# A change to a kernel

A Trainium2 kernel in raw Bass. Each change is traced through the code before it is run; then its result is given, and at the end why.

## The inputs

From the reference program:

~~~python
kernel_name = 'mk_gnn_preln_d2_gnn_r32_3b72fb'
~~~

The reference program's inputs, by name, type and shape:

~~~text
x: float32 [3125, 32]
src: int32 [103125]
dst: int32 [103125]
edge_attr_4: float32 [103125, 4]
edge_attr_8: float32 [103125, 8]
L0_gnn_W1: float32 [8, 64]
L0_gnn_b1: float32 [64]
L0_gnn_W2: float32 [64, 64]
L0_gnn_b2: float32 [64]
L0_gnn_W3: float32 [64, 256]
L0_gnn_b3: float32 [256]
L0_gnn_Ws: float32 [8, 8]
L0_gnn_Wv: float32 [8, 8]
~~~

## The kernel

This version passes the check below. Parts that the changes do not touch are left out, as marked.

~~~python
from contextlib import ExitStack
import concourse.bass as bass
from concourse import mybir
F32 = mybir.dt.float32
BF16 = mybir.dt.bfloat16
FP16 = mybir.dt.float16
I32 = mybir.dt.int32
ALU = mybir.AluOpType
ACT = mybir.ActivationFunctionType
X = mybir.AxisListType.X
P = 128
N, F, E = 3125, 32, 103125
MUL, HR, NB = 8, 64, 8
NTP = 4 * MUL * MUL
TG = 8
TH = TG // 2
GROUPS = 102
TILES = GROUPS * TG
BLOCKS = -(-N // P)
LAST = N - (BLOCKS - 1) * P
WT = 8
WG = 64
US = MUL + 1
VEC = 3 * US * MUL
MV = VEC + MUL
KEYS = BLOCKS * WT
COLS = BLOCKS * P
ACOLS = 3136
# ... lines 29 to 35 stand in the diff
C_VEC = C_MSG / 3.0 ** 0.5
C_SELF = MUL ** -0.5
def build(nc, x, src, dst, first, sh, rad, w1, w2, w3, bias12, b3, wself, perm, ident, spread, out):
    h_table = nc.dram_tensor("h_table", (COLS, F), F32, kind="Internal").ap()
    msg_table = nc.dram_tensor("msg_table", (GROUPS, P, TG * F), F32, kind="Internal").ap()
    ctx = ExitStack()
    with ctx:
        def sb(name, shape, dt):
            return ctx.enter_context(nc.sbuf_tensor(name, shape, dt))
        def sem(name):
            return ctx.enter_context(nc.semaphore(name))
        ps = ctx.enter_context(nc.psum_tensor("ps", [P, 8, 512], F32))
# ... lines 48 to 50 left out
        agg_ps = ps[0:WG, 7, 0:MV]
        turn_ps = ps[0:F, 7, 256:256 + WG]
        counts = sb("counts", [P, BLOCKS, ACOLS], FP16)
        packed = sb("packed", [P, COLS], F32)
        agg_t = packed[0:F, :]
        rad_sb = packed[32:32 + 2 * NB, 0:2048].rearrange("p (s n) -> p s n", s=4)
        w1_sb = packed[32:32 + 2 * NB, 2048:2048 + P]
# ... lines 58 to 63 stand in the diff
        w3_sb = sb("w3_sb", [P, NTP], F32)
        b12_sb = sb("b12_sb", [P, 2], F32)
        b3_rows = sb("b3_rows", [P, NTP], BF16)
        ones_bf = sb("ones_bf", [P, P], BF16)
        wself_sb = sb("wself_sb", [F, F], F32)
        perm_sb = sb("perm_sb", [F, F], F32)
        iota_a = sb("iota_a", [P, P], FP16)
# ... lines 71 to 79 left out
        hot = sb("hot", [P, TH * P + TH * KEYS + TG * WG], F32)
# ... lines 81 to 83 left out
        work = sb("work", [P, TH * 192 + TG * MV], F32)
        prod_s = work[:, 0:TH * 192].rearrange("p (t n) -> p t n", t=TH)
        terms = work[:, TH * 192:].rearrange("p (t n) -> p t n", t=TG)
        vec_terms = terms[:, :, 0:VEC].rearrange("p t (i n) -> p t i n", i=3)
        t01 = sb("t01", [P, TH, MUL], F32)
        agg_sb = sb("agg_sb", [WG, F], F32)
        ident_w = sb("ident_w", [WG, WG], F32)
        stage = sb("stage", [P, 2, 2, KEYS], FP16)
# ... lines 92 to 97 stand in the diff
        scratch_f = carve(early, 4 * TILES, TILES)
        x_in, h_in, xc_in, sq_in = (nodes(carve(early, 5 * TILES + k * NF, NF)) for k in range(4))
        free = counts[:, 0:EARLY, :].rearrange("p a b -> p (a b)").bitcast(F32)
        iota_all = free[:, 0:ACOLS]
        oh_all = free[:, ACOLS:3 * ACOLS].rearrange("p (s n) -> p s n", s=2)
        rows = free[:, 3 * ACOLS:3 * ACOLS + 4 * TG * (F + 1)].rearrange("p (s t f) -> p s t f", s=4, t=TG)
# ... lines 104 to 117 stand in the diff
        s_iota = sem("s_iota")
        s_b3 = sem("s_b3")
        s_b3rows = sem("s_b3rows")
        s_htab = sem("s_htab")
        s_ht = sem("s_ht")
        s_htc = sem("s_htc")
        s_self = sem("s_self")
        s_selfc = sem("s_selfc")
        s_rad = [sem(f"s_rad{k}") for k in range(4)]
        s_sh = [sem(f"s_sh{k}") for k in range(4)]
        s_gather = [sem(f"s_gather{k}") for k in range(4)]
        s_idx = [sem(f"s_idx{k}") for k in range(4)]
        s_dot = sem("s_dot")
        s_prep = sem("s_prep")
        s_l1, s_y1, s_l2, s_y2 = sem("s_l1"), sem("s_y1"), sem("s_l2"), sem("s_y2")
        s_tpw, s_prod, s_sum, s_msg, s_whole = sem("s_tpw"), sem("s_prod"), sem("s_sum"), sem("s_msg"), sem("s_whole")
        s_cur, s_dist, s_lane, s_key, s_place = sem("s_cur"), sem("s_dist"), sem("s_lane"), sem("s_key"), sem("s_place")
        s_addc = sem("s_addc")
# ... lines 136 to 142 stand in the diff
        s_ready, s_all, s_scat, s_scats, s_sumst, s_spread = (sem("s_ready"), sem("s_all"), sem("s_scat"), sem("s_scats"),
                                                              sem("s_sumst"), sem("s_spread"))
        s_rows = [sem(f"s_rows{k}") for k in range(4)]
        s_grows = [sem(f"s_grows{k}") for k in range(4)]
        s_layer0, s_cleared, s_alliota = sem("s_layer0"), sem("s_cleared"), sem("s_alliota")
# ... lines 148 to 155 stand in the diff
                for k in range(1, 5):
                    step(4 * i + k, k % 4, i + 1 + k // 4, False, False)
            step(GROUPS - 1, 1, (GROUPS - 2) // 4 + 1, False, True)
        def dense(eng):
            eng.wait_ge(s_dense, 1)
            return nc.values_load(dense_sb[0:1, 0:1], engines=[eng.engine], min_val=0, max_val=1,
                                  skip_runtime_bounds_check_because="a comparison's result")
        def general(eng):
            return 1 - dense(eng)
# ... lines 165 to 173 left out
        def _(sp):
            full = BLOCKS - 1
            sp.wait_ge(s_init, 1)
            sp.dma_start(x_in[:, 0:full, :], x[0:full * P, :].rearrange("(b p) f -> p b f", p=P)).then_inc(s_x, 16)
            sp.dma_start(x_in[0:LAST, full, :], x[full * P:N, :]).then_inc(s_x, 16)
            sp.dma_start(ident_sb, ident).then_inc(s_in, 16)
            sp.dma_start(ident_w[:, :], ident[0:WG, 0:WG]).then_inc(s_in, 16)
            for to, fr in ((w1_sb, w1), (w2_sb[:, :], w2), (w3_sb[:, :], w3), (b12_sb[:, :], bias12),
                           (wself_sb[:, :], wself), (perm_sb[:, :], perm)):
                sp.dma_start(to, fr).then_inc(s_in, 16)
# ... lines 184 to 193 left out
            sp.dma_start(h_table.rearrange("(b p) f -> p b f", p=P), h_in).then_inc(s_htab, 16)
# ... lines 195 to 210 left out
            loads(GROUPS - 5, 1, 1, False, True)
            with sp.If(general(sp)):
                sp.wait_ge(s_stored, 16 * GROUPS)
                sp.wait_ge(s_ready, 1)
                def fetch(g, slot, use, first_step, last):
                    if not first_step:
# ... lines 217 to 244 stand in the diff
                pool.sem_inc(s_go, 1)
                for t in range(TG):
                    nc.gpsimd.indirect_dma_start(
                        h_src[:, slot % 2, t, :], None, h_table,
                        bass.IndirectOffsetOnAxis(ap=idx_sb[:, slot, t:t + 1], axis=0)).then_inc(s_gather[slot], 16)
            def prepare(g, slot, use, first_step, last):
                if not last:
# ... lines 252 to 254 left out
                pool.wait_ge(s_gather[slot], 16 * TG * use)
                pool.wait_ge(s_sh[slot], 16 * use)
# ... lines 257 to 263 left out
                nc.gpsimd.tensor_tensor(both, hv, sh1.unsqueeze(3).to_broadcast((P, TG, 3, MUL)), ALU.mult).then_inc(s_dot, 1)
# ... lines 265 to 267 left out
                nc.gpsimd.tensor_tensor(lhs_s[:, slot % 2, :, 8:16], both[:, :, 0, :], both[:, :, 1, :], ALU.add).then_inc(s_dot, 1)
                pool.wait_ge(s_dot, 3 * g + 2)
                nc.gpsimd.tensor_tensor(lhs_s[:, slot % 2, :, 8:16], lhs_s[:, slot % 2, :, 8:16], both[:, :, 2, :], ALU.add).then_inc(s_dot, 1)
                pool.wait_ge(s_dot, 3 * g + 3)
                nc.gpsimd.tensor_tensor(both, hv, sh0.unsqueeze(3).to_broadcast((P, TG, 3, MUL)), ALU.mult).then_inc(s_prep, 1)
# ... lines 273 to 278 stand in the diff
                    if not first_step:
                        pool.wait_ge(s_scats, TILES + TG * g - 3 * TG)
                    nc.gpsimd.tensor_copy(idx_sb[:, slot, :], src_all[:, bass.ds(g * TG, TG)]).then_inc(s_fetch, 1)
                    pool.wait_ge(s_fetch, g + 1)
                    pool.sem_inc(s_go, 1)
# ... lines 284 to 288 left out
        @block.tensor
        def _(pe):
            pe.wait_ge(s_in, 16 * 10)
# ... lines 292 to 305 stand in the diff
            def layer1(g, slot, use):
                pe.wait_ge(s_rad[slot], 16 * use)
                pe.wait_ge(s_y2, g)
                nc.tensor.matmul(mlp_ps, w1_sb, rad_sb[:, slot, :], start=True, stop=True).then_inc(s_l1, 1)
            def layer2(g, slot):
                pe.wait_ge(s_y1, g + 1)
                nc.tensor.matmul(mlp_ps, w2_sb[:, :], y2[:, slot % 2, :], start=True, stop=True).then_inc(s_l2, 1)
            def weights(g, slot, half, first_step):
                pe.wait_ge(s_y2, g + 1)
                if not first_step:
                    pe.wait_ge(s_prod, 2 * g + half - 1)
                q = slice(64 * half, 64 * half + 64)
                for two in range(2):
                    nc.tensor.matmul(tpw_ps[:, half, two * 512:two * 512 + 512], ones_bf[q, :],
                                     b3_rows[q, :].unsqueeze(1).to_broadcast((64, 2, NTP)), start=True, stop=False)
                    for t in (2 * two, 2 * two + 1):
                        m = nc.tensor.matmul(tpw_ps[:, half, t * NTP:(t + 1) * NTP], y2[q, slot % 2, t * P:(t + 1) * P],
                                             w3_sb[q, :], start=False, stop=(t == 2 * two + 1))
                m.then_inc(s_tpw, 1)
            def count_pairs(g, half, first_step):
                pairs = (2 * half, 2 * half + 1)
                pe.wait_ge(s_lane, 2 * g + half + 1)
                pe.wait_ge(s_key, 2 * g + half + 1)
                for pair in pairs:
                    if not (first_step and pair < 2):
                        pe.wait_ge(s_stage, 4 * g + pair - 1)
                    for t in (2 * pair, 2 * pair + 1):
                        m = nc.tensor.matmul(cnt_ps[:, pair % 2, (t % 2) * KEYS:(t % 2 + 1) * KEYS],
                                             oh_a[:, half, t % TH, :], oh_k[:, half, t % TH, :], start=True, stop=True)
                    m.then_inc(s_cnt, 1)
            def aggregate(g, half):
                pe.wait_ge(s_msg, 2 * g + half + 1)
                pe.wait_ge(s_place, 2 * g + half + 1)
                if half == 0:
                    pe.wait_ge(s_aggadd, g + 1)
                for t in range(half * TH, half * TH + TH):
                    m = nc.tensor.matmul(agg_ps, oh_w[:, t, :], terms[:, t, :], start=(t == 0), stop=(t == TG - 1))
# ... lines 343 to 348 stand in the diff
                if not last:
                    layer1(g + 1, (slot + 1) % 4, use + (slot == 3))
                weights(g, slot, 1, first_step)
                if not last:
                    layer2(g + 1, (slot + 1) % 4)
            def scatter(landed, done):
                def sum_rows(g, slot, use, first_step, last):
                    pe.wait_ge(landed[slot], use * (16 if landed is s_rows else 16 * TG))
                    for t in range(TG):
                        pe.wait_ge(s_all, done + TG * g + t + 1)
                        for b in range(BANKS):
                            m = nc.tensor.matmul(ps[0:F + 1, b, 0:BANK], rows[:, slot, t, :], oh_all[:, t % 2, b * BANK:(b + 1) * BANK],
                                                 start=(first_step and t == 0), stop=(last and t == TG - 1))
                        m.then_inc(s_scats, 1)
                every_group(pe, sum_rows)
                pe.wait_ge(s_scats, done + TILES)
                pe.sem_inc(s_scat, 1)
# ... lines 366 to 386 stand in the diff
                every_group(pe, only_weights)
                pe.wait_ge(s_prod, 2 * GROUPS)
                scatter(s_rows, 0)
            pe.wait_ge(s_layer0, 1)
            for b in range(BLOCKS):
                m = nc.tensor.matmul(ps[:, b // 16, (b % 16) * F:(b % 16 + 1) * F], agg_t[:, b * P:(b + 1) * P], perm_sb[:, :],
# ... lines 393 to 432 stand in the diff
                    act.wait_ge(s_tpw, 2 * g - 2)
                nc.scalar.activation(y2[:, slot % 2, :], mlp_ps, ACT.Silu, bias=b12_sb[:, 0:1]).then_inc(s_y1, 1)
# ... lines 435 to 437 left out
            def lanes(g, slot, half, first_step):
                act.wait_ge(s_cur, g + 1)
                if not first_step:
                    act.wait_ge(s_cnt, 4 * g + 2 * half - 2)
                for k in range(TH):
                    m = nc.scalar.activation(oh_a[:, half, k, :], iota_a[:, :], ACT.Abs, scale=-1.0,
                                             bias=cur[:, slot % 2, 0, half * TH + k:half * TH + k + 1])
                m.then_inc(s_dist, 1)
                act.wait_ge(s_dist, 2 * g + half + 1)
                nc.scalar.activation(oh_a[:, half, :, :], oh_a[:, half, :, :], ACT.Relu, scale=-1.0, bias=1.0).then_inc(s_lane, 1)
            def unload(g, half, first_step):
                for pair in (2 * half, 2 * half + 1):
                    act.wait_ge(s_cnt, 4 * g + pair + 1)
                    if not (first_step and pair < 2):
# ... lines 452 to 464 stand in the diff
            def only_silu(g, slot, use, first_step, last):
                if not last:
                    silu1(g + 1, (slot + 1) % 4, first_step)
                    silu2(g + 1, (slot + 1) % 4)
                act.wait_ge(s_whole, g + 1)
# ... lines 470 to 480 stand in the diff
            def link(ins):
# ... lines 482 to 509 stand in the diff
            nc.vector.tensor_scalar(w3_sb[:, 128:NTP], w3_sb[:, 128:NTP], C_MSG, None, ALU.mult)
            nc.vector.tensor_scalar(wself_sb[:, :], wself_sb[:, :], C_SELF, None, ALU.mult)
            nc.vector.tensor_scalar(b3_f[:, 1, 0:64], b3_f[:, 0, 0:64], C_MSG, None, ALU.mult)
            nc.vector.tensor_scalar(b3_f[:, 1, 64:128], b3_f[:, 0, 64:128], C_VEC, None, ALU.mult)
            link(nc.vector.tensor_scalar(b3_f[:, 1, 128:NTP], b3_f[:, 0, 128:NTP], C_MSG, None, ALU.mult))
# ... lines 515 to 519 left out
            nc.vector.tensor_tensor(b3_parts[:, 2, :], b3_f[:, 0, :], b3_parts[:, 1, :], ALU.subtract).then_inc(s_b3, 1)
# ... lines 521 to 532 left out
            nc.vector.tensor_reduce(chk[:, 3:4], tables[:, 2:3, :], X, ALU.min)
            link(nc.vector.tensor_tensor(scratch_f[:, 0:TILES - SPAN + 1], first_bc[:, SPAN - 1:TILES],
                                         first_bc[:, 0:TILES - SPAN + 1], ALU.subtract))
            link(nc.vector.tensor_reduce(chk[:, 4:5], scratch_f[:, 0:TILES - SPAN + 1], X, ALU.min))
            for k, (op, bound) in enumerate(((ALU.is_le, WT - 1), (ALU.is_ge, 0), (ALU.is_le, WG - 1), (ALU.is_ge, 0), (ALU.is_ge, 1))):
                nc.vector.tensor_scalar(chk[:, k:k + 1], chk[:, k:k + 1], float(bound), None, op)
            link(nc.vector.memset(chk[:, 6:7], 1.0))
# ... lines 540 to 550 stand in the diff
                dve.wait_ge(s_cur, g + 1)
                if not first_step:
                    dve.wait_ge(s_cnt, 4 * g + 2 * half - 2)
                for k in range(TH):
                    t = half * TH + k
                    m = nc.vector.tensor_scalar(oh_k[:, half, k, :], iota_k[:, :], cur[:, slot % 2, 1, t:t + 1], None, ALU.is_equal)
                m.then_inc(s_key, 1)
            def places(g, slot, half, first_step):
                if not first_step:
                    dve.wait_ge(s_agg, 2 * g + half - 1)
                ts = slice(half * TH, half * TH + TH)
                nc.vector.tensor_tensor(oh_w[:, ts, :], iota_w[:, :].unsqueeze(1).to_broadcast((P, TH, WG)),
                                        cur[:, slot % 2, 2, ts].unsqueeze(2).to_broadcast((P, TH, WG)), ALU.is_equal).then_inc(s_place, 1)
            def products(g, slot, half, first_step, between):
                ts = slice(half * TH, half * TH + TH)
                w = tpw_ps[:, half, :].rearrange("p (t n) -> p t n", n=NTP)
                if half == 0:
                    dve.wait_ge(s_prep, g + 1)
                dve.wait_ge(s_tpw, 2 * g + half + 1)
                if not (first_step and half == 0):
                    dve.wait_ge(s_sum, 2 * g + half)
                nc.vector.tensor_tensor(prod_s.rearrange("p t (u w) -> p t u w", w=MUL),
                                        w[:, :, 0:192].rearrange("p t (u w) -> p t u w", w=MUL),
                                        lhs_s[:, slot % 2, ts, :].unsqueeze(3).to_broadcast((P, TH, 24, MUL)), ALU.mult)
                between(0)
                for i in range(3):
                    m = nc.vector.tensor_tensor(vec_terms[:, ts, i, 0:64].rearrange("p t (u w) -> p t u w", w=MUL),
                                                w[:, :, 192:256].rearrange("p t (u w) -> p t u w", w=MUL),
                                                lhs_v[:, slot % 2, ts, i, :].unsqueeze(3).to_broadcast((P, TH, MUL, MUL)), ALU.mult)
                    if i < 2:
                        between(i + 1)
                m.then_inc(s_prod, 1)
                between(3)
            def scalar_sums(g, half):
                ts = slice(half * TH, half * TH + TH)
                dve.wait_ge(s_prod, 2 * g + half + 1)
                nc.vector.tensor_reduce(t01[:, :, :], prod_s[:, :, 128:192].rearrange("p t (u w) -> p t w u", w=MUL), X, ALU.add).then_inc(s_t01, 1)
                nc.vector.tensor_reduce(terms[:, ts, VEC:MV], prod_s[:, :, 0:128].rearrange("p t (u w) -> p t w u", w=MUL), X, ALU.add).then_inc(s_sum, 1)
            def vector_part(g, slot, half):
                ts = slice(half * TH, half * TH + TH)
                dve.wait_ge(s_t01, 2 * g + half + 1)
                nc.vector.tensor_tensor(vec_terms[:, ts, :, 64:72], t01[:, :, :].unsqueeze(2).to_broadcast((P, TH, 3, MUL)),
                                        sh_sb[:, slot, ts, 1:4].unsqueeze(3).to_broadcast((P, TH, 3, MUL)), ALU.mult).then_inc(s_msg, 1)
            def add_count(g, t, base):
                dve.wait_ge(s_stage, 4 * g + t // 2 + 1)
                dve.wait_ge(s_addc, TG * g + t)
                to = counts[:, :, bass.ds(base, WT)]
                nc.vector.tensor_tensor(to, to, stage[:, t // 2 % 2, t % 2, :].rearrange("p (b w) -> p b w", w=WT), ALU.add).then_inc(s_addc, 1)
            def reduce_aggregate(g):
                dve.wait_ge(s_agg, 2 * g + 2)
                nc.vector.tensor_copy(agg_sb[:, 0:MUL], agg_ps[:, VEC:MV])
                nc.vector.tensor_reduce(agg_sb[:, MUL:F].rearrange("p (i w) -> p i w", i=3),
                                        agg_ps[:, 0:VEC].rearrange("p (i u w) -> p i w u", i=3, u=US), X, ALU.add).then_inc(s_aggred, 1)
            def add_aggregate(g, base):
                dve.wait_ge(s_turn, g + 1)
                dve.wait_ge(s_aggadd, g + 1)
                to = agg_t[:, bass.ds(base, WG)]
                nc.vector.tensor_tensor(to, to, turn_ps, ALU.add).then_inc(s_aggadd, 1)
            def bases_of(tile, n):
                return nc.values_load_multi_w_load_instructions(
                    first_sb[0:1, bass.ds(tile, n)], engines=[mybir.EngineType.DVE], min_val=0, max_val=N,
                    skip_runtime_bounds_check_because="destinations are node numbers, and the padding's is N")[1]
            def nothing(k):
                pass
            def step(g, slot, use, first_step, last):
                if first_step:
                    late, now, before = nothing, bases_of(0, TH), None
# ... lines 618 to 624 stand in the diff
                        dve.wait_ge(s_place, 2 * g)
# ... lines 626 to 643 stand in the diff
                    vector_part(g, slot, half)
                dve.wait_ge(s_msg, 2 * g + 2)
# ... lines 646 to 648 left out
                nc.vector.tensor_copy(msg[:, :, 0:MUL], terms[:, :, VEC:MV])
# ... lines 650 to 652 left out
                m.then_inc(s_whole, 1)
            def all_places(done):
                def tiles(g, slot, use, first_step, last):
# ... lines 656 to 658 left out
                    for t in range(TG):
                        if not (first_step and t < 2):
                            dve.wait_ge(s_scats, done + TG * g + t - 1)
                        nc.vector.tensor_scalar(oh_all[:, t % 2, :], iota_all, cur[:, 0, 0, t:t + 1], None, ALU.is_equal).then_inc(s_all, 1)
# ... lines 663 to 672 stand in the diff
                for t in range(TH, TG):
                    add_count(GROUPS - 1, t, bases[t])
                add_aggregate(GROUPS - 1, bases[0])
                dve.wait_ge(s_aggadd, GROUPS + 1)
            with dve.Else():
                every_group(dve, only_messages)
                dve.wait_ge(s_prep, GROUPS)
                nc.vector.memset(rows[:, :, :, F:F + 1], 1.0).then_inc(s_ready, 1)
                dve.wait_ge(s_alliota, 1)
                all_places(0)
                dve.wait_ge(s_scat, 1)
                for b in range(BANKS):
                    m = nc.vector.tensor_tensor(agg_t[:, b * BANK:(b + 1) * BANK], agg_t[:, b * BANK:(b + 1) * BANK],
                                                ps[0:F, b, 0:BANK], ALU.add)
                m.then_inc(s_aggadd, 1)
                dve.wait_ge(s_aggadd, 1)
            dve.sem_inc(s_layer0, 1)
            n_fin = [0]
            def then(ins):
# ... lines 692 to 724 stand in the diff
    import concourse.bacc as bacc
    from concourse.bass_utils import run_bass_kernel_spmd
    f32, i32 = np.float32, np.int32
    padded = TILES * P
    def pad(a, fill=0):
        a = np.asarray(a)
        to = np.full((padded,) + a.shape[1:], fill, a.dtype)
# ... lines 732 to 749 left out
    wself[0:MUL, 0:MUL] = L0_gnn_Ws
    perm[range(MUL), range(MUL)] = 1
    for i in range(3):
        wself[MUL + i:F:3, MUL + i * MUL:MUL + (i + 1) * MUL] = L0_gnn_Wv
# ... lines 754 to 760 stand in the diff
        "perm": perm, "ident": np.eye(P, dtype=f32), "spread": spread,
    }
    nc = bacc.Bacc("TRN2", target_bir_lowering=False, num_devices=1)
    args = [nc.dram_tensor(n, a.shape, mybir.dt.from_np(a.dtype), kind="ExternalInput").ap() for n, a in arrays.items()]
    out = nc.dram_tensor("out_0", (N, F), F32, kind="ExternalOutput").ap()
    build(nc, *args, out)
    return run_bass_kernel_spmd(nc, [arrays], core_ids=[0]).results[0]["out_0"]
~~~

## The check

Each version is built for the chip and then run in the instruction-level simulator with its race detector on. The run must end, and the outputs must be finite and agree with the reference within bounds. A version can fail by a data race, a semaphore race, a deadlock, NaN or inf, wrong values, a read of memory that it has not written, or a refusal by the build. The simulator fills memory that was never written with NaN and refuses most reads of bytes that still belong to an earlier tile.

## Change 1, to the kernel above

~~~diff
--- before.py
+++ after.py
@@ -29,7 +29,11 @@
 NF = BLOCKS * F
 SPAN = 16
 BANKS, BANK = 7, ACOLS // 7
-PARTS = 3 * F + 1
+PARTS = 2 * F + 1
+BB = 7
+HALF = 12
+LOW = 2048.0
+POOL_ROWS, ACT_ROWS = 9, 9
 EARLY = 19
 EPS = 1e-5
 C_MSG = (2.0 * MUL) ** -0.5 / 16.0 ** 0.5
@@ -58,6 +62,7 @@
         first_sb = packed[64:65, 0:TILES].bitcast(I32)
         tables = sb("tables", [P, 3, TILES], FP16)
         stat = sb("stat", [P, 4, BLOCKS], F32)
+        zero = sb("zero", [P, 1], F32)
         checks = sb("checks", [P, 8], F32)
         dense_sb = sb("dense_sb", [1, 1], I32)
         w2_sb = sb("w2_sb", [P, P], F32)
@@ -92,6 +97,8 @@
         early = counts[:, EARLY:BLOCKS, :].rearrange("p a b -> p (a b)").bitcast(F32)
         def carve(flat, start, n):
             return flat[:, start:start + n]
+        def cleared(first_row, end):
+            return counts[:, first_row:end, :].rearrange("p a b -> p (a b)").bitcast(F32)
         def nodes(flat):
             return flat.rearrange("p (b f) -> p b f", f=F)
         src_all, dst_all, first_bc, scratch_i = (carve(early, k * TILES, TILES).bitcast(I32) for k in range(4))
@@ -104,14 +111,17 @@
         msg = free[:, 4 * ACOLS - TG * F:4 * ACOLS].rearrange("p (t f) -> p t f", t=TG)
         sums_t = free[0:F + 1, 4 * ACOLS:5 * ACOLS]
         spread_sb = free[0:F + 1, 5 * ACOLS:5 * ACOLS + PARTS]
+        x_turned = nodes(carve(early, 5 * TILES + 4 * NF + P + 2 * NTP + 3 * NTP // 2, NF))
         ident_sb = carve(early, 5 * TILES + 4 * NF, P)
         b3_f = carve(early, 5 * TILES + 4 * NF + P, 2 * NTP)[0:1, :].rearrange("p (a n) -> p a n", a=2)
         b3_parts = carve(early, 5 * TILES + 4 * NF + P + 2 * NTP, 3 * NTP // 2)[0:1, :].bitcast(BF16).rearrange("p (a n) -> p a n", a=3)
         x_1, h_1, xc_1 = (nodes(carve(work[:, :], k * NF, NF)) for k in range(3))
         sq_1 = nodes(y2[:, :, :].rearrange("p a b -> p (a b)")[:, 0:NF])
-        parts = hot.bitcast(BF16)[:, 0:BLOCKS * PARTS].rearrange("p (b f) -> p b f", f=PARTS)
+        parts = hot.bitcast(FP16)[:, 0:BLOCKS * PARTS].rearrange("p (b f) -> p b f", f=PARTS)
         s_in = sem("s_in")
         s_x = sem("s_x")
+        s_zero = sem("s_zero")
+        s_turned = sem("s_turned")
         s_root = sem("s_root")
         s_edges = sem("s_edges")
         s_init = sem("s_init")
@@ -136,7 +146,8 @@
         s_t01 = sem("s_t01")
         s_cnt, s_stage = sem("s_cnt"), sem("s_stage")
         s_agg, s_aggred, s_turn, s_aggadd = sem("s_agg"), sem("s_aggred"), sem("s_turn"), sem("s_aggadd")
-        s_x1, s_fin, s_parts, s_mean, s_res, s_out = (sem("s_x1"), sem("s_fin"), sem("s_parts"), sem("s_mean"),
+        s_turning = sem("s_turning")
+        s_x1, s_x1c, s_fin, s_parts, s_mean, s_res, s_out = (sem("s_x1"), sem("s_x1c"), sem("s_fin"), sem("s_parts"), sem("s_mean"),
                                                       sem("s_res"), sem("s_out"))
         s_check, s_verdict, s_dense = sem("s_check"), sem("s_verdict"), sem("s_dense")
         s_stored = sem("s_stored")
@@ -148,8 +159,11 @@
         s_h1 = sem("s_h1")
         s_fetch, s_go = sem("s_fetch"), sem("s_go")
         block = ctx.enter_context(nc.Block())
+        def result_ps(b):
+            return ps[:, b // BB, (b % BB) * PARTS:(b % BB + 1) * PARTS]
         S_VAR = 7
         S_H = 13
+        S_HALF = 15
         def every_group(eng, step):
             step(0, 0, 1, True, False)
             with eng.Fori(0, (GROUPS - 2) // 4) as i:
@@ -217,28 +231,23 @@
                         sp.wait_ge(s_scats, TG * g - 3 * TG)
                     sp.dma_start(rows[:, slot, :, 0:F], msg_table[bass.ds(g, 1), :, :].rearrange("a p (t f) -> (a p) t f", f=F)).then_inc(s_rows[slot], 16)
                 fetch_groups(sp, fetch)
-            sp.wait_ge(s_layer0, 1)
-            sp.dma_start(x_1[:, 0:full, :], x[0:full * P, :].rearrange("(b p) f -> p b f", p=P)).then_inc(s_x, 16)
-            sp.wait_ge(s_mean, 1)
-            sp.dma_start(x_1[0:LAST, full, :], x[full * P:N, :]).then_inc(s_x, 16)
             with sp.If(general(sp)):
                 sp.dma_start(spread_sb, spread).then_inc(s_spread, 16)
-                sp.wait_ge(s_h1, 1)
+                sp.wait_ge(s_h1, 2)
                 sp.dma_start(h_table.rearrange("(b p) f -> p b f", p=P), h_1).then_inc(s_htab, 16)
-            sp.wait_ge(s_res, 1)
-            sp.dma_start(out[0:full * P, :].rearrange("(b p) f -> p b f", p=P), h_1[:, 0:full, :]).then_inc(s_out, 16)
+            for k, b in enumerate(range(0, full, BB)):
+                sp.wait_ge(s_res, k + 1)
+                n = min(BB, full - b)
+                sp.dma_start(out[b * P:(b + n) * P, :].rearrange("(b p) f -> p b f", p=P), h_1[:, b:b + n, :]).then_inc(s_out, 16)
             sp.dma_start(out[full * P:N, :], h_1[0:LAST, full, :]).then_inc(s_out, 16)
-            sp.wait_ge(s_out, 32)
+            sp.wait_ge(s_out, 16 * (-(-full // BB) + 1))
             sp.wait_ge(s_htab, 16)
         @block.gpsimd
         def _(pool):
             nc.gpsimd.iota(iota_a[:, :], pattern=[[1, P]], base=0, channel_multiplier=0, allow_small_or_imprecise_dtypes=True).then_inc(s_iota, 1)
             nc.gpsimd.iota(iota_k[:, :], pattern=[[1, KEYS]], base=0, channel_multiplier=0, allow_small_or_imprecise_dtypes=True).then_inc(s_iota, 1)
             nc.gpsimd.iota(iota_w[:, :], pattern=[[1, WG]], base=0, channel_multiplier=0, allow_small_or_imprecise_dtypes=True).then_inc(s_iota, 1)
-            pool.wait_ge(s_dense, 1)
-            with pool.If(general(pool)):
-                nc.gpsimd.iota(iota_all, pattern=[[1, ACOLS]], base=0, channel_multiplier=0,
-                               allow_small_or_imprecise_dtypes=True).then_inc(s_alliota, 1)
+            nc.gpsimd.memset(cleared(0, POOL_ROWS), 0.0).then_inc(s_cleared, 1)
             pool.wait_ge(s_htab, 16)
             def gather(slot, use):
                 pool.wait_ge(s_idx[slot], 16 * use)
@@ -273,6 +282,9 @@
             gather(0, 1)
             every_group(pool, prepare)
             with pool.If(general(pool)):
+                pool.wait_ge(s_cleared, 3)
+                nc.gpsimd.iota(iota_all, pattern=[[1, ACOLS]], base=0, channel_multiplier=0,
+                               allow_small_or_imprecise_dtypes=True).then_inc(s_alliota, 1)
                 pool.wait_ge(s_htab, 32)
                 pool.wait_ge(s_scats, TILES)
                 def regather(g, slot, use, first_step, last):
@@ -292,14 +304,19 @@
             pe.wait_ge(s_init, S_H)
             for b in range(BLOCKS):
                 m = nc.tensor.matmul(ps[0:F, b // 4, (b % 4) * P:(b % 4 + 1) * P], h_in[:, b, :], ident_sb, start=True, stop=True)
-            m.then_inc(s_ht, 1)
-            pe.wait_ge(s_htc, 1)
+                if b % 4 == 3 or b == BLOCKS - 1:
+                    m.then_inc(s_ht, 1)
             pe.wait_ge(s_init, S_H + 1)
-            for c in range(-(-COLS // 512)):
-                n = min(512, COLS - c * 512)
-                m = nc.tensor.matmul(ps[0:F, c, 0:n], wself_sb[:, :], agg_t[:, c * 512:c * 512 + n], start=True, stop=True)
-            m.then_inc(s_self, 1)
-            pe.wait_ge(s_selfc, 1)
+            pe.wait_ge(s_turned, 2)
+            for c in range(BANKS):
+                pe.wait_ge(s_htc, c + 1)
+                n = min(4, BLOCKS - 4 * c)
+                nc.tensor.matmul(ps[0:F, c, 0:n * P], wself_sb[:, :], agg_t[:, c * 512:c * 512 + n * P], start=True, stop=False)
+                for k in range(n):
+                    m = nc.tensor.matmul(ps[0:F, c, k * P:(k + 1) * P], x_turned[:, 4 * c + k, :], ident_sb,
+                                         start=False, stop=(k == n - 1))
+                m.then_inc(s_self, 1)
+            pe.wait_ge(s_selfc, BANKS)
             pe.wait_ge(s_check, 1)
             nc.tensor.matmul(ps[0:1, 7, 0:1], checks[:, 5:6], checks[:, 6:7], start=True, stop=True).then_inc(s_verdict, 1)
             pe.wait_ge(s_b3rows, 16 * 6)
@@ -343,6 +360,7 @@
                 m.then_inc(s_agg, 1)
             def turn(g):
                 pe.wait_ge(s_aggred, g + 1)
+                pe.sem_inc(s_turning, 1)
                 nc.tensor.matmul(turn_ps, agg_sb[:, :], ident_w[:, :], start=True, stop=True).then_inc(s_turn, 1)
             def only_weights(g, slot, use, first_step, last):
                 weights(g, slot, 0, first_step)
@@ -366,21 +384,23 @@
             def step(g, slot, use, first_step, last):
                 weights(g, slot, 0, first_step)
                 if not first_step:
+                    aggregate(g - 1, 0)
+                count_pairs(g, 0, first_step)
+                if not last:
+                    layer1(g + 1, (slot + 1) % 4, use + (slot == 3))
+                weights(g, slot, 1, first_step)
+                if not first_step:
                     aggregate(g - 1, 1)
-                count_pairs(g, 0, first_step)
-                if not last:
-                    layer1(g + 1, (slot + 1) % 4, use + (slot == 3))
+                if not last:
+                    layer2(g + 1, (slot + 1) % 4)
+                count_pairs(g, 1, first_step)
                 if not first_step:
                     turn(g - 1)
-                weights(g, slot, 1, first_step)
-                if not last:
-                    layer2(g + 1, (slot + 1) % 4)
-                aggregate(g, 0)
-                count_pairs(g, 1, first_step)
             layer1(0, 0, 1)
             layer2(0, 0)
             with pe.If(dense(pe)):
                 every_group(pe, step)
+                aggregate(GROUPS - 1, 0)
                 aggregate(GROUPS - 1, 1)
                 turn(GROUPS - 1)
             with pe.Else():
@@ -393,40 +413,56 @@
                                      start=True, stop=True)
             m.then_inc(s_x1, 1)
             with pe.If(dense(pe)):
-                pe.wait_ge(s_parts, 1)
-                for b in range(BLOCKS):
-                    cols = min(P, ACOLS - b * P)
-                    for k in range(BLOCKS):
-                        m = nc.tensor.matmul(ps[0:cols, b // 5, (b % 5) * PARTS:(b % 5 + 1) * PARTS], counts[:, k, b * P:b * P + cols],
-                                             parts[:, k, :], start=(k == 0), stop=(k == BLOCKS - 1))
-                m.then_inc(s_fin, 1)
+                halves = ((0, HALF), (HALF, BLOCKS))
+                for part, (k0, k1) in enumerate(halves):
+                    pe.wait_ge(s_parts, part + 1)
+                    if part == 0:
+                        pe.wait_ge(s_x1c, 1)
+                    for b in range(BLOCKS):
+                        cols = min(P, ACOLS - b * P)
+                        for k in range(k0, k1):
+                            m = nc.tensor.matmul(result_ps(b)[0:cols], counts[:, k, b * P:b * P + cols],
+                                                 parts[:, k, :], start=(b % BB == 0 and k == 0),
+                                                 stop=(part == 1 and k == BLOCKS - 1 and (b % BB == BB - 1 or b == BLOCKS - 1)))
+                        if part == 1 and (b % BB == BB - 1 or b == BLOCKS - 1):
+                            m.then_inc(s_fin, 1)
             with pe.Else():
-                pe.wait_ge(s_mean, 2)
+                pe.wait_ge(s_x1c, 1)
+                pe.wait_ge(s_parts, 2)
                 scatter(s_grows, TILES)
                 pe.wait_ge(s_sumst, 1)
                 pe.wait_ge(s_spread, 16)
                 for b in range(BLOCKS):
                     cols = min(P, ACOLS - b * P)
-                    m = nc.tensor.matmul(ps[0:cols, b // 5, (b % 5) * PARTS:(b % 5 + 1) * PARTS], sums_t[:, b * P:b * P + cols],
-                                         spread_sb, start=True, stop=True)
-                m.then_inc(s_fin, 1)
+                    m = nc.tensor.matmul(result_ps(b)[0:cols], sums_t[:, b * P:b * P + cols], spread_sb, start=True, stop=True)
+                    if b % BB == BB - 1 or b == BLOCKS - 1:
+                        m.then_inc(s_fin, 1)
         @block.scalar
         def _(act):
             def root(variance_ready, count):
                 act.wait_ge(variance_ready, count)
                 nc.scalar.activation(stat[:, 1, :], stat[:, 3, :], ACT.Sqrt).then_inc(s_root, 1)
+            def clear(first_row, end):
+                n = (end - first_row) * ACOLS // 2
+                return nc.scalar.copy(cleared(first_row, end), zero[:, :].to_broadcast((P, n)))
+            act.wait_ge(s_zero, 1)
+            before = 2
+            clear(POOL_ROWS, POOL_ROWS + before)
+            act.wait_ge(s_x, 32)
+            nc.scalar.copy(x_turned[:, :, 0:MUL], x_in[:, :, 0:MUL]).then_inc(s_turned, 1)
+            nc.scalar.copy(x_turned[:, :, MUL:F].rearrange("p b (i w) -> p b i w", i=3),
+                           x_in[:, :, MUL:F].rearrange("p b (w i) -> p b i w", i=3)).then_inc(s_turned, 1)
             root(s_init, S_VAR)
+            clear(POOL_ROWS + before, POOL_ROWS + ACT_ROWS).then_inc(s_cleared, 1)
             act.wait_ge(s_in, 16 * 10)
-            act.wait_ge(s_ht, 1)
-            for b in range(0, BLOCKS, 4):
-                n = min(4, BLOCKS - b) * P
-                m = nc.scalar.copy(agg_t[:, b * P:b * P + n], ps[0:F, b // 4, 0:n])
-            m.then_inc(s_htc, 1)
-            act.wait_ge(s_self, 1)
-            for c in range(-(-COLS // 512)):
-                n = min(512, COLS - c * 512)
-                m = nc.scalar.copy(agg_t[:, c * 512:c * 512 + n], ps[0:F, c, 0:n])
-            m.then_inc(s_selfc, 1)
+            for b in range(BANKS):
+                act.wait_ge(s_ht, b + 1)
+                n = min(4, BLOCKS - 4 * b) * P
+                nc.scalar.copy(agg_t[:, b * 512:b * 512 + n], ps[0:F, b, 0:n]).then_inc(s_htc, 1)
+            for c in range(BANKS):
+                act.wait_ge(s_self, c + 1)
+                n = min(4, BLOCKS - 4 * c) * P
+                nc.scalar.copy(agg_t[:, c * 512:c * 512 + n], ps[0:F, c, 0:n]).then_inc(s_selfc, 1)
             def silu1(g, slot, first_step):
                 act.wait_ge(s_l1, g + 1)
                 if not first_step:
@@ -452,13 +488,13 @@
                         act.wait_ge(s_addc, TG * g + 2 * pair - 2)
                     nc.scalar.copy(stage[:, pair % 2, :, :].rearrange("p a b -> p (a b)"), cnt_ps[:, pair % 2, :]).then_inc(s_stage, 1)
             def step(g, slot, use, first_step, last):
-                lanes(g, slot, 0, first_step)
                 unload(g, 0, first_step)
                 if not last:
                     silu1(g + 1, (slot + 1) % 4, first_step)
                 lanes(g, slot, 1, first_step)
                 if not last:
                     silu2(g + 1, (slot + 1) % 4)
+                    lanes(g + 1, slot + 1, 0, False)
                 unload(g, 1, first_step)
             silu1(0, 0, True)
             silu2(0, 0)
@@ -470,11 +506,16 @@
                 act.dma_start(msg_table[bass.ds(g, 1), :, :].rearrange("a p n -> (a p) n"),
                               msg[:, :, :].rearrange("p t f -> p (t f)")).then_inc(s_stored, 16)
             with act.If(dense(act)):
+                lanes(0, 0, 0, True)
                 every_group(act, step)
             with act.Else():
                 every_group(act, only_silu)
                 act.wait_ge(s_stored, 16 * GROUPS)
-            root(s_mean, S_VAR + 1)
+            act.wait_ge(s_x1, 1)
+            nc.scalar.copy(carve(work[:, :], 0, NF), ps[:, 0:2, :].rearrange("p a b -> p (a b)")[:, 0:NF]).then_inc(s_x1c, 1)
+            for k, (b0, b1) in enumerate(((0, HALF), (HALF, BLOCKS))):
+                act.wait_ge(s_mean, k * S_HALF + S_VAR - 1)
+                nc.scalar.activation(stat[:, 1, b0:b1], stat[:, 3, b0:b1], ACT.Sqrt).then_inc(s_root, 1)
         @block.vector
         def _(dve):
             n_init = [0]
@@ -482,28 +523,32 @@
                 n_init[0] += 1
                 ins.then_inc(s_init, 1)
                 dve.wait_ge(s_init, n_init[0])
-            def layer_norm(of, to, xc, sq, step, layer):
-                step(nc.vector.tensor_reduce(stat[:, 0, :], of, X, ALU.add))
-                step(nc.vector.tensor_scalar(stat[:, 1, :], stat[:, 0, :], 1.0 / F, None, ALU.mult))
-                step(nc.vector.tensor_tensor(xc, of, stat[:, 1, :].unsqueeze(2).to_broadcast((P, BLOCKS, F)), ALU.subtract))
+            def layer_norm(of, to, xc, sq, step, root, b0, b1):
+                def st(k):
+                    return stat[:, k, b0:b1]
+                def wide(k):
+                    return st(k).unsqueeze(2).to_broadcast((P, b1 - b0, F))
+                of, to, xc, sq = (a[:, b0:b1, :] for a in (of, to, xc, sq))
+                step(nc.vector.tensor_reduce(st(0), of, X, ALU.add))
+                step(nc.vector.tensor_scalar(st(1), st(0), 1.0 / F, None, ALU.mult))
+                step(nc.vector.tensor_tensor(xc, of, wide(1), ALU.subtract))
                 step(nc.vector.tensor_tensor(sq, xc, xc, ALU.mult))
-                step(nc.vector.tensor_reduce(stat[:, 2, :], sq, X, ALU.add))
-                step(nc.vector.tensor_scalar(stat[:, 3, :], stat[:, 2, :], 1.0 / F, EPS, ALU.mult, ALU.add))
-                dve.wait_ge(s_root, layer)
-                step(nc.vector.reciprocal(stat[:, 0, :], stat[:, 1, :]))
-                step(nc.vector.tensor_tensor(stat[:, 2, :], stat[:, 0, :], stat[:, 0, :], ALU.mult))
-                step(nc.vector.tensor_tensor(stat[:, 2, :], stat[:, 2, :], stat[:, 3, :], ALU.mult))
-                step(nc.vector.tensor_scalar(stat[:, 2, :], stat[:, 2, :], -0.5, 1.5, ALU.mult, ALU.add))
-                step(nc.vector.tensor_tensor(stat[:, 0, :], stat[:, 0, :], stat[:, 2, :], ALU.mult))
-                step(nc.vector.scalar_tensor_tensor(out=to, in0=xc, scalar=0.0,
-                                                    in1=stat[:, 0, :].unsqueeze(2).to_broadcast((P, BLOCKS, F)),
-                                                    op0=ALU.max, op1=ALU.mult))
+                step(nc.vector.tensor_reduce(st(2), sq, X, ALU.add))
+                step(nc.vector.tensor_scalar(st(3), st(2), 1.0 / F, EPS, ALU.mult, ALU.add))
+                dve.wait_ge(s_root, root)
+                step(nc.vector.reciprocal(st(0), st(1)))
+                step(nc.vector.tensor_tensor(st(2), st(0), st(0), ALU.mult))
+                step(nc.vector.tensor_tensor(st(2), st(2), st(3), ALU.mult))
+                step(nc.vector.tensor_scalar(st(2), st(2), -0.5, 1.5, ALU.mult, ALU.add))
+                step(nc.vector.tensor_tensor(st(0), st(0), st(2), ALU.mult))
+                step(nc.vector.scalar_tensor_tensor(out=to, in0=xc, scalar=0.0, in1=wide(0), op0=ALU.max, op1=ALU.mult))
             link(nc.vector.memset(x_in[:, BLOCKS - 1:BLOCKS, :], 0.0))
-            nc.vector.memset(counts[:, 0:EARLY, :].rearrange("p a b -> p (a b)").bitcast(F32), 0.0)
+            nc.vector.memset(zero[:, :], 0.0).then_inc(s_zero, 1)
+            nc.vector.memset(cleared(POOL_ROWS + ACT_ROWS, EARLY), 0.0).then_inc(s_cleared, 1)
             nc.vector.memset(ones_bf[:, :], 1.0)
             nc.vector.memset(b3_rows[:, :], 0.0).then_inc(s_b3, 1)
             dve.wait_ge(s_x, 32)
-            layer_norm(x_in, h_in, xc_in, sq_in, link, 1)
+            layer_norm(x_in, h_in, xc_in, sq_in, link, 1, 0, BLOCKS)
             dve.wait_ge(s_in, 16 * 10)
             nc.vector.tensor_scalar(w3_sb[:, 0:64], w3_sb[:, 0:64], C_MSG, None, ALU.mult)
             nc.vector.tensor_scalar(w3_sb[:, 64:128], w3_sb[:, 64:128], C_VEC, None, ALU.mult)
@@ -540,11 +585,12 @@
             nc.vector.tensor_reduce(chk[:, 5:6], chk[:, 0:5], X, ALU.min).then_inc(s_check, 1)
             dve.wait_ge(s_verdict, 1)
             nc.vector.tensor_scalar(dense_sb[:, :], ps[0:1, 7, 0:1], P - 0.5, None, ALU.is_ge).then_inc(s_dense, 1)
-            dve.wait_ge(s_ht, 1)
+            dve.wait_ge(s_self, BANKS)
             dve.wait_ge(s_htab, 16)
             dve.wait_ge(s_b3rows, 16 * 6)
             dve.wait_ge(s_b3, 4)
             dve.wait_ge(s_iota, 3)
+            dve.wait_ge(s_cleared, 3)
             def current(g, slot):
                 nc.vector.tensor_copy(cur[:, slot % 2, :, :], tables[:, :, bass.ds(g * TG, TG)]).then_inc(s_cur, 1)
             def keys(g, slot, half, first_step):
@@ -618,7 +664,6 @@
                 else:
                     bases = bases_of(TG * g - TG, TG + TH)
                     late, now, before = bases[TH:TG], bases[TG:], bases[0]
-                keys(g, slot, 0, first_step)
                 if not last:
                     if not first_step:
                         dve.wait_ge(s_lane, 2 * g)
@@ -626,18 +671,24 @@
                     current(g + 1, slot + 1)
                 places(g, slot, 0, first_step)
                 products(g, slot, 0, first_step, nothing if first_step else lambda k: add_count(g - 1, TH + k, late[k]))
+                keys(g, slot, 1, first_step)
                 scalar_sums(g, 0)
-                keys(g, slot, 1, first_step)
+                places(g, slot, 1, first_step)
                 vector_part(g, slot, 0)
-                if not first_step:
-                    reduce_aggregate(g - 1)
-                places(g, slot, 1, first_step)
-                products(g, slot, 1, first_step, lambda k: add_count(g, k, now[k]))
+                def others(k):
+                    add_count(g, k, now[k])
+                    if k == 0 and not first_step:
+                        reduce_aggregate(g - 1)
+                products(g, slot, 1, first_step, others)
+                if not last:
+                    keys(g + 1, slot + 1, 0, False)
                 if not first_step:
                     add_aggregate(g - 1, before)
                 scalar_sums(g, 1)
                 vector_part(g, slot, 1)
             def only_messages(g, slot, use, first_step, last):
+                if not first_step:
+                    dve.wait_ge(s_whole, g)
                 for half in range(2):
                     products(g, slot, half, first_step, nothing)
                     scalar_sums(g, half)
@@ -663,10 +714,11 @@
                 every_group(dve, tiles)
             with dve.If(dense(dve)):
                 dve.wait_ge(s_dense, 1)
-                nc.vector.memset(early, 0.0).then_inc(s_cleared, 1)
-                dve.wait_ge(s_cleared, 1)
+                nc.vector.tensor_copy(early, zero[:, :].to_broadcast((P, (BLOCKS - EARLY) * ACOLS // 2))).then_inc(s_cleared, 1)
+                dve.wait_ge(s_cleared, 4)
                 dve.sem_inc(s_aggadd, 1)
                 current(0, 0)
+                keys(0, 0, 0, True)
                 every_group(dve, step)
                 bases = bases_of(TILES - TG, TG)
                 reduce_aggregate(GROUPS - 1)
@@ -692,33 +744,32 @@
                 n_fin[0] += 1
                 ins.then_inc(s_mean, 1)
                 dve.wait_ge(s_mean, n_fin[0])
-            then(nc.vector.memset(x_1[:, BLOCKS - 1:BLOCKS, :], 0.0))
-            dve.wait_ge(s_x1, 1)
-            dve.wait_ge(s_x, 64)
-            x_flat, flat = carve(work[:, :], 0, NF), ps[:, 0:2, :].rearrange("p a b -> p (a b)")[:, 0:NF]
-            then(nc.vector.tensor_tensor(x_flat, x_flat, flat, ALU.add))
-            layer_norm(x_1, h_1, xc_1, sq_1, then, 2)
-            dve.sem_inc(s_h1, 1)
-            nc.vector.memset(parts[:, :, 3 * F:PARTS], 1.0)
-            then(nc.vector.tensor_copy(parts[:, :, 0:F], h_1))
-            then(nc.vector.tensor_tensor(xc_1, h_1, parts[:, :, 0:F], ALU.subtract))
-            then(nc.vector.tensor_copy(parts[:, :, F:2 * F], xc_1))
-            nc.vector.tensor_tensor(parts[:, :, 2 * F:3 * F], xc_1, parts[:, :, F:2 * F], ALU.subtract).then_inc(s_parts, 1)
+            dve.wait_ge(s_x1c, 1)
+            nc.vector.memset(parts[:, :, 2 * F:PARTS], 1.0)
+            for k, (b0, b1) in enumerate(((0, HALF), (HALF, BLOCKS))):
+                layer_norm(x_1, h_1, xc_1, sq_1, then, k + 2, b0, b1)
+                dve.sem_inc(s_h1, 1)
+                then(nc.vector.tensor_copy(parts[:, b0:b1, 0:F], h_1[:, b0:b1, :]))
+                then(nc.vector.tensor_tensor(xc_1[:, b0:b1, :], h_1[:, b0:b1, :], parts[:, b0:b1, 0:F], ALU.subtract))
+                nc.vector.tensor_scalar(parts[:, b0:b1, F:2 * F], xc_1[:, b0:b1, :], LOW, None, ALU.mult).then_inc(s_parts, 1)
             with dve.If(general(dve)):
                 all_places(TILES)
                 dve.wait_ge(s_scat, 2)
+                dve.wait_ge(s_parts, 2)
                 for b in range(BANKS):
                     m = nc.vector.tensor_copy(sums_t[:, b * BANK:(b + 1) * BANK], ps[0:F + 1, b, 0:BANK])
                 m.then_inc(s_sumst, 1)
-            dve.wait_ge(s_fin, 1)
-            for b in range(5):
-                v = ps[:, b, 0:5 * PARTS].rearrange("p (b f) -> p b f", f=PARTS)
-                nc.vector.tensor_reduce(h_1[:, 5 * b:5 * b + 5, :], v[:, :, 0:3 * F].rearrange("p b (s f) -> p b f s", s=3), X, ALU.add)
-                m = nc.vector.tensor_scalar(stat[:, 0, 5 * b:5 * b + 5].unsqueeze(2), v[:, :, 3 * F:PARTS], 1.0, None, ALU.max)
-            then(m)
-            then(nc.vector.reciprocal(stat[:, 1, :], stat[:, 0, :]))
-            then(nc.vector.tensor_tensor(h_1, h_1, stat[:, 1, :].unsqueeze(2).to_broadcast((P, BLOCKS, F)), ALU.mult))
-            nc.vector.tensor_tensor(h_1, h_1, x_1, ALU.add).then_inc(s_res, 1)
+            for bank, b0 in enumerate(range(0, BLOCKS, BB)):
+                b1 = min(b0 + BB, BLOCKS)
+                dve.wait_ge(s_fin, bank + 1)
+                v = ps[:, bank, 0:(b1 - b0) * PARTS].rearrange("p (b f) -> p b f", f=PARTS)
+                of, mean = stat[:, 0, b0:b1], stat[:, 1, b0:b1]
+                nc.vector.tensor_scalar(xc_1[:, b0:b1, :], v[:, :, F:2 * F], 1.0 / LOW, None, ALU.mult)
+                then(nc.vector.tensor_scalar(of.unsqueeze(2), v[:, :, 2 * F:PARTS], 1.0, None, ALU.max))
+                nc.vector.reciprocal(mean, of)
+                then(nc.vector.tensor_tensor(h_1[:, b0:b1, :], xc_1[:, b0:b1, :], v[:, :, 0:F], ALU.add))
+                then(nc.vector.tensor_tensor(h_1[:, b0:b1, :], h_1[:, b0:b1, :], mean.unsqueeze(2).to_broadcast((P, b1 - b0, F)), ALU.mult))
+                nc.vector.tensor_tensor(h_1[:, b0:b1, :], h_1[:, b0:b1, :], x_1[:, b0:b1, :], ALU.add).then_inc(s_res, 1)
 def kernel(x, src, dst, edge_attr_4, edge_attr_8, L0_gnn_W1, L0_gnn_b1, L0_gnn_W2, L0_gnn_b2, L0_gnn_W3, L0_gnn_b3,
            L0_gnn_Ws, L0_gnn_Wv):
     import numpy as np
@@ -754,7 +805,7 @@
         perm[range(MUL + i * MUL, MUL + (i + 1) * MUL), range(MUL + i, F, 3)] = 1
     spread = np.zeros((F + 1, PARTS), f32)
     spread[range(F), range(F)] = 1
-    spread[F, 3 * F] = 1
+    spread[F, 2 * F] = 1
     arrays = {
         "x": np.asarray(x), "src": src_p, "dst": dst_p, "first": np.ascontiguousarray(dst_p[0:1, :]), "sh": sh_p, "rad": rad_p,
         "w1": w1, "w2": w2, "w3": w3, "bias12": b12, "b3": np.asarray(L0_gnn_b3).reshape(1, NTP), "wself": wself,
~~~

### Trace

1. Hunks in order.
- Constants: PARTS 97 to 65, BB=7, HALF=12, LOW=2048, POOL_ROWS=ACT_ROWS=9.
- `zero` [P,1], `cleared()`, `x_turned` in `early`; `parts` becomes FP16; new `s_zero`, `s_turned`, `s_turning`, `s_x1c`; `result_ps` on banks 0–3; S_HALF=15.
- SP: x is no longer reloaded; output is stored in 7-block chunks on `s_res`; `s_h1` is waited at 2.
- Pool: memset of rows 0–8; `iota_all` moves to the end.
- PE: transposes and self connection go bank by bank, with x accumulated; `turn` adds `s_turning`; the step order changes; the final sum has two halves.
- ACT: clears, `x_turned`, per-bank copies, lanes one group ahead, x_1 copied from PSUM, two Sqrt waits on `s_mean`.
- DVE: `layer_norm` takes a block range; keys run one group ahead; new step order; new tail.
- Host: `spread[F, 2 * F]`.

2. Do the `early` slices fit? `x_turned` starts at 4080+3200+128+512+384 = 8304 and ends at 9104. `early` has 6·3136/2 = 9408 words, and `b3_parts` ends at 8304. It fits without overlap.

3. Clearing. Pool covers rows 0–8, ACT 9–10 and 11–17, DVE 18, so all of 0–18. `s_cleared` gets one increment each from Pool, ACT (on its second clear, behind the first in ScalarE's strict FIFO) and DVE, making 3. DVE's wait at 3 therefore needs all three. In the dense branch `tensor_copy(early, ...)` makes 4, and DVE waits at 4. `zero` is written by DVE and read by DVE much later; `s_zero` → ACT → `s_turned` → PE → `s_self` → `dve.wait_ge(s_self, BANKS)` orders it. That wait also covers PE's last read of `x_turned` and `ident_sb`; `s_htab` covers `h_in`.

4. Self connection. `s_ht` rises at b = 3,7,11,15,19,23,24, seven times for BANKS=7. For c=6, n=min(4,1)=1. The `wself` matmul opens bank c with start=True over n·128 columns, and the x matmuls add with start=False. PE overwrites bank c only after `s_htc` c+1. The turn puts x[MUL+3w+i] at MUL+8i+w, the inverse of `perm`. ACT reads `x_in` after `s_x` 32, which follows the memset through SP's `s_init` wait. This holds.

5. Could the reordered dense step wait on itself? At g=0, `lanes(0,0,0,True)` and `keys(0,0,0,True)` give `s_lane`=`s_key`=1 for `count_pairs(0,0)`; aggregates are skipped.
At a middle g, PE's `aggregate(g-1,0)` needs `s_msg` 2g-1, `s_place` 2g-1 and `s_aggadd` g, all from DVE step g-1. DVE's `places(g,0)` needs `s_agg` 2g-1, which that aggregate gives. `keys(g+1,0)` and `lanes(g+1,0)` wait `s_cnt` 4g+2, given by `count_pairs(g,0)`. `places(g,1)` and `reduce_aggregate(g-1)` wait `s_agg` 2g, given by PE after `weights(g,1)`, whose `s_prod` 2g comes from step g-1. `turn(g-1)` then feeds `add_aggregate(g-1)`. In `products(g,0)`, `add_count(g-1,4..7)` needs `s_stage` up to 4g, from ACT's `unload(g-1,1)`, whose `s_addc` need is 8g-4 at most. No circle appears.
At the end, `aggregate(101,0)` needs `s_aggadd` 102, which is 1 plus adds 0..100. It is met.

6. Does bank 7 lose partial sums? `turn` has start=True in the bank of `agg_ps`. It stands after `aggregate(g-1,1)` and before the next `aggregate(g,0)`, so no open group is cleared. `s_turning` is incremented and never waited on, so it orders nothing.

7. Final sums in PSUM. Block b uses bank b//7, columns (b%7)·65, at most 455 of 512. Only b=0,7,14,21 with k=0 has start, each with 128 output partitions. The Trainium skill's PSUM page says that `first_mm` clears the bits of the whole bank over the quadrants written; later blocks then find clear bits, overwrite at k=0 and accumulate afterwards. Part 1 has no start and adds. Banks 0–1 held the x1 result, which ACT copies before `s_x1c`; PE waits on that.

8. Tail buffers. `x_1`, `h_1`, `xc_1` take 2400 of `work`'s 768+1792 = 2560 words. ACT's write to `work` follows `s_x1`, which follows `s_layer0` and so the last readers of `terms`. FP16 high part plus a residual scaled by 2048 and divided back is accurate. The DVE adds take only one PSUM input each.

9. Counting `s_mean` by hand. `n_fin = [0]`, and `then` increments once per call. The old leading `then(memset)` and `then(tensor_tensor(x_flat...))` are removed. `layer_norm` makes twelve step calls: sum, mean, subtract, square, sum, variance (6), then reciprocal, three on st(2), one on st(0), and the output (12). The first layer confirms this: one `link` plus 6 is S_VAR=7, and one plus 12 is S_H=13.

10. First trip, k=0: variance brings `s_mean` to 6. ACT waits `k * S_HALF + S_VAR - 1` = 6, runs Sqrt, and `s_root` goes from 1 to 2. DVE's `dve.wait_ge(s_root, 2)` passes. The norm ends at 12, the copy to `parts` at 13, the subtraction at 14. The last instruction of the trip, `tensor_scalar(...).then_inc(s_parts, 1)`, is not inside `then`. `sem_inc(s_h1, 1)` is a different semaphore.

11. Second trip, k=1: it starts at 14, so variance brings `s_mean` to 20. DVE then stops at `dve.wait_ge(s_root, 3)`. ACT waits for 15+7-1 = 21 before the Sqrt that would make `s_root` 3. Could something else supply the 21st increment? The only printed increment of `s_mean` is in `then`, and DVE's next `then` is the reciprocal, behind the `s_root` wait. Each waits for the other: S_HALF is 15 while one half makes 14 increments.

12. Do both branches meet it? The half loop stands outside every `If`, so both dense and general inputs reach it. PE then stays at `s_parts` 2, and SP at `s_res` 1 (or `s_h1` 2).

13. Ranking. The circle between DVE and ACT at `s_mean` 20 is certain on every schedule, and no race or illegal operand was found before it. Lines left out around the hidden waits are not judged. The forecast is a hang in the second half of the second layer norm.

Verdict before the run: it deadlocks (chance of passing: 3 in 100).

### Result

The version deadlocked.

~~~text
DeadlockException: Deadlock detected!
simulate(): machine quiescent with 47 timeline(s) still parked — deadlock:
  core 0 I-2466: parked on SemWait { wait: SyncWait { sync_type: semaphore, id: 159, ant_name: Some("s_parts"), wait_mode: sem_ge_imm, wait_value: Some(2), wait_reg: None }, receive_overhead_ns: 29 }
  core 0 I-2483: parked on DeviceAc
~~~

## Why change 1 failed

Another version passed the same check. Against the failing version:

~~~diff
--- before.py
+++ after.py
@@ -163,7 +163,7 @@
             return ps[:, b // BB, (b % BB) * PARTS:(b % BB + 1) * PARTS]
         S_VAR = 7
         S_H = 13
-        S_HALF = 15
+        S_HALF = 14
         def every_group(eng, step):
             step(0, 0, 1, True, False)
             with eng.Fori(0, (GROUPS - 2) // 4) as i:
@@ -418,13 +418,14 @@
                     pe.wait_ge(s_parts, part + 1)
                     if part == 0:
                         pe.wait_ge(s_x1c, 1)
-                    for b in range(BLOCKS):
+                    for b in (*range(BLOCKS - 2), BLOCKS - 1, BLOCKS - 2):
                         cols = min(P, ACOLS - b * P)
+                        closes = part == 1 and (b % BB == BB - 1 or b == BLOCKS - 2)
                         for k in range(k0, k1):
                             m = nc.tensor.matmul(result_ps(b)[0:cols], counts[:, k, b * P:b * P + cols],
                                                  parts[:, k, :], start=(b % BB == 0 and k == 0),
-                                                 stop=(part == 1 and k == BLOCKS - 1 and (b % BB == BB - 1 or b == BLOCKS - 1)))
-                        if part == 1 and (b % BB == BB - 1 or b == BLOCKS - 1):
+                                                 stop=(closes and k == BLOCKS - 1))
+                        if closes:
                             m.then_inc(s_fin, 1)
             with pe.Else():
                 pe.wait_ge(s_x1c, 1)
~~~

`S_HALF = 15` is wrong: one trip of the half loop raises `s_mean` by 14, twelve through `layer_norm(..., then, ...)` and two through the `then` around the copy and the subtraction. The trip's last instruction increments `s_parts`, not `s_mean`.

ACT waits for `k * S_HALF + S_VAR - 1`. At k=0 that is 6, reached by the sixth `then`, so the first Sqrt runs, `s_root` becomes 2 and the trip ends with `s_mean` at 14 and `s_parts` at 1. At k=1 ACT wants 21. The second variance brings only 14 + 6 = 20, then DVE stops at `dve.wait_ge(s_root, root)` with root 3. Only the second Sqrt raises `s_root` to 3, and only DVE's next `then` raises `s_mean` to 21. `s_parts` therefore never reaches 2, which is the wait the message names; the printed part of the message, which is cut short, does not name the DVE and ACT pair, but the arithmetic fixes it.

`S_HALF = 14` makes the wait 20 and cures the circle. The reordering of the last two blocks does not touch it. The deciding rule is the semaphore count in the code. A chip would hang too: the waits are unsatisfiable there, a cause of hangs that the Trainium skill's page on debugging hangs lists.

The trace in hindsight. Steps 9 to 11 decided it: twelve plus two calls of `then` make 14, so `s_mean` stands at 20 while ACT waits for 21. Recounting the slices, the semaphore values of the dense loop and the tail sizes gives the same figures. Step 12's reading that PE stays at `s_parts` 2 is the wait printed in the message. The result settles nothing about the later reads of the final PSUM sums, which this version does not reach; step 7 did not look at which matmul carries the last `stop`, and whether the old order would have failed there is not run.

To carry over. When a loop's waits are computed from a stride constant, count the increments that one trip really makes, leaving out instructions that signal another semaphore, and evaluate the wait for the second trip.
